# A change to a kernel

A Trainium2 kernel in Tile. Each change is traced through the code before it is run; then its result is given, and at the end why.

## The inputs

The reference program's inputs, by name, type and shape:

~~~text
x: float32 [4, 1024, 512]
cond_1024: float32 [4, 512]
mask_BxS_bf1: bool [4, 1024]
L0_cond_torus_dist: float32 [1, 1024, 1024]
L0_cond_ln1_g: float32 [512]
L0_cond_ln1_b: float32 [512]
L0_cond_Wqkv: float32 [512, 1536]
L0_cond_Wout: float32 [512, 512]
L0_cond_torus_scale: float32 [16]
L0_cond_ln2_g: float32 [512]
L0_cond_ln2_b: float32 [512]
L0_cond_W1: float32 [512, 2048]
L0_cond_b1: float32 [2048]
L0_cond_W2: float32 [2048, 512]
L0_cond_b2: float32 [512]
L0_cond_Wt: float32 [512, 1024]
L0_cond_bt: float32 [1024]
L1_cond_g1: float32 [512]
L1_cond_w_ada1: float32 [1024, 512]
L1_cond_b_ada1: float32 [1024]
L1_cond_w_qkv: float32 [1536, 512]
L1_cond_b_qkv: float32 [1536]
L1_cond_w_proj: float32 [512, 512]
L1_cond_b_proj: float32 [512]
L1_cond_g2: float32 [512]
L1_cond_w_ada2: float32 [1024, 512]
L1_cond_b_ada2: float32 [1024]
L1_cond_w_fc1: float32 [2048, 512]
L1_cond_b_fc1: float32 [2048]
L1_cond_w_fc2: float32 [512, 2048]
L1_cond_b_fc2: float32 [512]
~~~

## The kernel

This version passes the check below. Parts that the changes do not touch are left out, as marked.

~~~python
from contextlib import ExitStack
import concourse.bass as bass
import concourse.tile as tile
from concourse import mybir
from concourse._compat import with_exitstack
from concourse.masks import make_identity
F32 = mybir.dt.float32
BF16 = mybir.dt.bfloat16
U8 = mybir.dt.uint8
AF = mybir.ActivationFunctionType
ALU = mybir.AluOpType
AX = mybir.AxisListType
PSUM = bass.MemoryType.PSUM
DRAM = bass.MemoryType.DRAM
P = 128
B, L, D, H, F = 4, 1024, 512, 16, 2048
HD = D // H
KT = D // P
FT = F // P
LT = L // P
NT = B * LT
NHG = D // P
HPG = H // NHG
QC = 256
NQ = QC // P
EPS = 1e-5
# ... lines 27 to 29 left out
MAGIC = 12582912.0
SCALE = float(HD) ** -0.5
ALL = {
    mybir.EngineType.PE, mybir.EngineType.DVE, mybir.EngineType.Activation, mybir.EngineType.Pool
}
@with_exitstack
def two_blocks(ctx: ExitStack, tc: tile.TileContext, a: dict, out: bass.AP):
    nc = tc.nc
    const = ctx.enter_context(tc.tile_pool(name="const", bufs=1))
    dram = ctx.enter_context(tc.tile_pool(name="dram", bufs=1, space=DRAM))
# ... lines 40 to 43 left out
    def row(pool, name, parts=P):
        v = a[name]
        t = pool.tile([parts, v.shape[0]], F32, name=f"row_{name}")
        nc.scalar.dma_start(t, v.partition_broadcast(parts))
        return t
    ident = const.tile([P, P], F32, name="ident")
    make_identity(nc, ident)
    identb = const.tile([P, P], BF16, name="identb")
    nc.vector.tensor_copy(identb, ident)
    ones = const.tile([P, P], F32, name="ones")
# ... lines 54 to 58 left out
    eps_rms = const.tile([P, 1], F32, name="eps_rms")
    nc.gpsimd.memset(eps_rms, RMS_EPS)
    g1c, b1c = column("L0_cond_ln1_g", KT), column("L0_cond_ln1_b", KT)
    g2c, b2c = column("L0_cond_ln2_g", KT), column("L0_cond_ln2_b", KT)
    btc = column("L0_cond_bt", 2 * KT)
    bf1c = column("L0_cond_b1", FT)
# ... lines 65 to 67 left out
    ada_rows = {
        n: [dram.tile([2, D], F32, name=f"ada{n}_{b}") for b in range(B)] for n in (1, 2)
    }
    squares = const.tile([P, NT], F32, name="squares")
    wf1 = dram.tile([P, KT, F], BF16, name="wf1_q")
    wf2 = dram.tile([P, FT, D], BF16, name="wf2_q")
    x1, x2, x3 = (
        [dram.tile([P, D], F32, name=f"x{n}_{t}") for t in range(NT)] for n in (1, 2, 3)
    )
    def copy(i, o, x):
        if i % 2:
            nc.vector.tensor_copy(o, x)
        else:
            nc.scalar.copy(o, x)
    def norm_stats(small, xs):
        n = len(xs)
        mv = small.tile([P, n, 2], F32, name="mv")
        for i, x in enumerate(xs):
            st = small.tile([P, 6], F32, name="bnst")
            nc.vector.bn_stats(st, x)
            nc.vector.bn_aggr(mv[:, i, :], st)
        rstd = small.tile([P, n], F32, name="rstd")
# ... lines 90 to 161 stand in the diff
        stats, prep, qkv, project = parts
        heads, sums, pt, es, lows, o_tiles, mask, accs = {}, {}, {}, {}, {}, {}, {}, {}
        def start(u, j):
            es[u, j] = begin(u[0], u[1], u[2] * NQ + u[3], j)
        def scores(u, c):
            b, hg, qc, qi = u
            qt = qc * NQ + qi
            if c == 0:
                if qi == 0:
                    sums[b, hg, qc] = small.tile([P, NQ, HPG], F32, name="sums")
                lows[u] = small.tile([P, HPG, 2], F32, name="low")
            qT, kT, _ = heads[b, hg]
            s = [ps_s.tile([P, 512], F32, name="scores", tag="s") for _ in range(HPG)]
            for j in range(HPG):
                rows = slice(j * HD, (j + 1) * HD)
                nc.tensor.matmul(
                    s[j], lhsT=qT[rows, bass.ts(qt, P)], rhs=kT[rows, bass.ts(c, 512)],
                    start=True, stop=mask[b] is None,
# ... lines 180 to 191 left out
        def turn(u, j, h2, engine):
            b, hg, qc, qi = u
            if qi == 0:
                pt[b, hg, qc, j, h2] = pts.tile([P, LT // 2, QC], F32, name="pt", tag=f"pt{h2}")
            tr = ps_mm.tile([P, LT // 2, P], F32, name="tr", tag="mm")
            for k in range(LT // 2):
                nc.tensor.transpose(
                    tr[:, k, :], es[u, j][:, bass.ts(h2 * (LT // 2) + k, P)], ident
                )
            engine(pt[b, hg, qc, j, h2][:, :, bass.ts(qi, P)], tr)
# ... lines 202 to 204 left out
                accs[pair] = ps_acc.tile([P, 2, QC], F32, name="acc", tag="acc")
# ... lines 206 to 243 left out
        nu = L // P
        SL = 8
        n_stats, n_prep, n_qkv, n_proj = pieces
        plan = {}
        def spread(gen, n, first, last):
            slots = [s for s in range(first, last) if s % SL > 5 or (s % 4 and s // SL % 2 == 0)]
            for p in range(n):
                plan.setdefault(slots[p * len(slots) // n], []).append((gen, 1))
            plan.setdefault(last - 1, []).append((gen, 1000))
        def in_turn(*gens):
            gens = list(gens)
            while gens:
                gen = gens.pop(0)
                for free in gen:
                    yield free
                    if free:
                        gens.append(gen)
                        break
        for b in range(B):
            first = b * NHG * nu
# ... lines 264 to 271 stand in the diff
                if b and hg == 1:
                    both = in_turn(project(b - 1, o_tiles), gen)
                    spread(both, n_proj + n_qkv, SL * (at + 2) + 2, SL * (at + nu))
                else:
                    spread(gen, n_qkv, SL * (at + 1), SL * (at + nu))
        end = len(units)
        spread(project(B - 1, o_tiles), n_proj, SL * (end + 2) + 2, SL * (end + nu))
        for gen in (stats(0), prep(0), qkv(0, 0, heads)):
            for _ in gen:
                pass
        mask[0] = masked(0)
        for j in range(HPG):
            start(units[0], j)
        ready = None
        with tc.manual_schedule(engines=ALL):
            for i in range(end + nu):
                now = units[i] if i < end else None
                old = units[i - 1] if 0 < i <= end else None
                pair = units[i - 3][:3] if i % 2 and 3 <= i < end + 3 else None
# ... lines 291 to 329 left out
        nc.scalar.activation(e, e, AF.Exp, bias=low, scale=-1.0, accum_out=total)
    with ExitStack() as st:
        wp = st.enter_context(tc.tile_pool(name="l0w", bufs=1))
        wqkv = wp.tile([P, KT, 3 * D], F32, name="wqkv")
        wout = wp.tile([P, KT, D], F32, name="wout")
        xp = st.enter_context(tc.tile_pool(name="l0x", bufs=5))
# ... lines 336 to 339 left out
        with tc.tile_pool(name="mod", bufs=1) as ap, tc.tile_pool(
# ... lines 341 to 370 left out
        tmp = st.enter_context(tc.tile_pool(name="l0t", bufs=2))
        hp = st.enter_context(tc.tile_pool(name="l0h", bufs=1))
        qkvp = st.enter_context(tc.tile_pool(name="l0qkv", bufs=2))
        dp = st.enter_context(tc.tile_pool(name="l0d", bufs=2))
        sp = st.enter_context(tc.tile_pool(name="l0s", bufs=9))
        pts = st.enter_context(tc.tile_pool(name="l0pt", bufs=6))
        op = st.enter_context(tc.tile_pool(name="l0o", bufs=LT))
        small = st.enter_context(tc.tile_pool(name="l0small", bufs=4))
        ps_s = st.enter_context(tc.tile_pool(name="l0ps_s", bufs=4, space=PSUM))
        ps_mm = st.enter_context(tc.tile_pool(name="l0ps_mm", bufs=3, space=PSUM))
        ps_acc = st.enter_context(tc.tile_pool(name="l0ps_acc", bufs=1, space=PSUM))
        hT, rows = {}, {}
# ... lines 383 to 388 left out
        def stats(b):
            mv = small.tile([P, LT, 2], F32, name="mv")
            for t in range(LT):
                st = small.tile([P, 6], F32, name="bnst")
                nc.vector.bn_stats(st, load_x(b, t))
                nc.vector.bn_aggr(mv[:, t, :], st)
                yield True
            rstd = small.tile([P, LT], F32, name="rstd")
            nc.scalar.activation(rstd, mv[:, :, 1], AF.Sqrt, bias=eps_ln)
            nc.vector.reciprocal(rstd, rstd)
            rows[b] = mv, rstd
            yield True
        def prep(b):
            mv, rstd = rows.pop(b)
            hT[b] = hp.tile([P, KT, L], F32, name="hT")
            xs = []
            for t in range(LT):
                x = load_x(b, t)
                nc.vector.tensor_scalar(
                    x, x, mv[:, t, 0:1], rstd[:, t : t + 1], ALU.subtract, ALU.mult
                )
                xs.append(x)
# ... lines 411 to 416 stand in the diff
                        nc.tensor.transpose(tr[:, i, :], xs[i][:, bass.ts(k, P)], ident)
                    nc.scalar.activation(
                        hT[b][:, k, bass.ts(t // 4, 512)],
                        tr.rearrange("p t q -> p (t q)"),
                        AF.Identity,
                        scale=mod_a[:, k, b : b + 1],
                        bias=mod_b[:, k, b : b + 1],
                    )
                    yield True
                xs = []
        def qkv(b, hg, heads):
            qT = qkvp.tile([P, L], F32, name="qT")
            kT = qkvp.tile([P, L], F32, name="kT")
            v = qkvp.tile([P, LT, P], F32, name="v")
            heads[b, hg] = qT, kT, v
            for half in range(2):
                for n, o in ((0, qT), (1, kT)):
                    mm = ps_mm.tile([P, 512], F32, name="qk_ps", tag="mm")
                    for k in range(KT):
                        nc.tensor.matmul(
                            mm,
                            lhsT=wqkv[:, k, bass.ds(n * D + hg * P, P)],
                            rhs=hT[b][:, k, bass.ts(half, 512)],
                            start=(k == 0),
                            stop=(k == KT - 1),
                        )
                        if k < KT - 1:
                            yield False
                    if n == 0:
                        nc.scalar.mul(o[:, bass.ts(half, 512)], mm, -SCALE)
                    else:
                        nc.vector.tensor_copy(o[:, bass.ts(half, 512)], mm)
                    yield True
                mm = ps_mm.tile([P, 4, P], F32, name="v_ps", tag="mm")
                for i in range(4):
                    for k in range(KT):
                        nc.tensor.matmul(
                            mm[:, i, :],
                            lhsT=hT[b][:, k, bass.ts(half * 4 + i, P)],
                            rhs=wqkv[:, k, bass.ds(2 * D + hg * P, P)],
                            start=(k == 0),
                            stop=(k == KT - 1),
                        )
                    if i < 3:
                        yield False
                nc.scalar.copy(v[:, half * 4 : half * 4 + 4, :], mm)
                yield True
# ... lines 464 to 482 left out
        def project(b, o_tiles):
# ... lines 484 to 491 left out
            oT = turned(0)
            yield True
            for t in range(LT):
                x = load_x(b, t)
                after = turned(t + 1) if t + 1 < LT else None
                yield True
                mm = ps_mm.tile([P, D], F32, name="out_ps", tag="mm")
                for k in range(KT):
                    nc.tensor.matmul(
                        mm, lhsT=oT[:, k, :], rhs=wout[:, k, :],
                        start=(k == 0), stop=(k == KT - 1),
                    )
                    if k == 1:
                        yield False
                nc.vector.tensor_tensor(x, mm, x, ALU.add)
                nc.sync.dma_start(x1[b * LT + t], x)
                oT = after
                yield True
# ... lines 510 to 667 stand in the diff
        nc.gpsimd.tensor_tensor(xn, xn, rows[:, 1, :], ALU.add)
        return xn
    def ada_load(pool, n, b):
        t = pool.tile([P, 2, D], F32, name="ada")
# ... lines 672 to 762 stand in the diff
            return sp.tile([P, L], F32, name="e")
        def half_l1(e, low, c, s):
            nc.vector.tensor_scalar(
                e[:, bass.ts(c, 512)], s, -SCALE, low[:, 0:1] if c else 3.0e38,
                ALU.mult, ALU.min, accum_out=low[:, c : c + 1],
            )
        def project(b, o_tiles):
            oqs, oqTs, deq, xs = {}, {}, {}, {}
# ... lines 771 to 780 stand in the diff
                    for k in range(KT):
                        nc.tensor.matmul(
                            mm, lhsT=oqTs[t - 3][:, k, :], rhs=wp1[:, k, :],
                            start=(k == 0), stop=(k == KT - 1),
                        )
                    x = xs[t - 3]
                    nc.vector.scalar_tensor_tensor(x, mm, deq[t - 3], x, ALU.mult, ALU.add)
                    nc.gpsimd.tensor_tensor(x, x, bp, ALU.add)
                    nc.sync.dma_start(x3[b * LT + t - 3], x)
                if 0 <= t - 4:
                    at = b * LT + t - 4
                    sq = tmp.tile([P, D], F32, name="sq", bufs=1)
                    nc.scalar.activation(
                        sq, xs.pop(t - 4), AF.Square, accum_out=squares[:, at : at + 1]
                    )
                yield True
# ... lines 797 to 803 stand in the diff
        w1 = wp.tile([P, KT, F], BF16, name="wf1")
        w2 = wp.tile([P, FT, D], BF16, name="wf2")
        b1r = row(wp, "L1_cond_b_fc1")
        b2r = row(wp, "L1_cond_b_fc2")
        magic = wp.tile([P, 1], F32, name="magic")
        nc.gpsimd.memset(magic, MAGIC)
        small = st.enter_context(tc.tile_pool(name="f1small", bufs=6))
        ps_h = st.enter_context(tc.tile_pool(name="f1ps_h", bufs=2, space=PSUM))
        ps_tr = st.enter_context(tc.tile_pool(name="f1ps_tr", bufs=2, space=PSUM))
        ps_o = st.enter_context(tc.tile_pool(name="f1ps_o", bufs=2, space=PSUM))
        adap = st.enter_context(tc.tile_pool(name="f1ada", bufs=2))
        tmp = st.enter_context(tc.tile_pool(name="f1t", bufs=3))
        xp = st.enter_context(tc.tile_pool(name="f1x", bufs=LT + 2))
        rows, xs, xns, xqs, xqTs, hs, hqs, hqTs, outs = {}, {}, {}, {}, {}, {}, {}, {}, {}
        HALF = F // 2
        rstd = wp.tile([P, NT], F32, name="rms_f")
        nc.scalar.activation(rstd, squares, AF.Sqrt, bias=eps_rms, scale=1.0 / D)
        nc.vector.reciprocal(rstd, rstd)
        for k in range(KT):
            nc.sync.dma_start(w1[:, k, :], wf1[:, k, :])
        def normed(t):
            if t % LT == 0:
                rows[t // LT] = ada_load(adap, 2, t // LT)
            xs[t] = xp.tile([P, D], F32, name="xr")
            nc.sync.dma_start(xs[t], x3[t])
            xns[t] = modulate(tmp, xs[t], rstd[:, t : t + 1], rows[t // LT])
        def quantised(t):
# ... lines 831 to 837 stand in the diff
            xqs[t] = xq, deq
        def turned(t):
            xq, deq = xqs.pop(t)
            tr = ps_tr.tile([P, KT, P], BF16, name="tr_x", tag="tr")
            for k in range(KT):
                nc.tensor.transpose(tr[:, k, :], xq[:, bass.ts(k, P)], identb)
            xqT = tmp.tile([P, KT, P], BF16, name="xqT")
            nc.scalar.copy(xqT, tr)
            xqTs[t] = xqT, deq
        def hidden(t, half):
            xqT, deq = xqTs[t]
            if half == 0:
                hs[t] = tmp.tile([P, F], F32, name="h")
            mm = ps_h.tile([P, 2, 512], F32, name="h_ps")
            for c in range(2):
                for k in range(KT):
                    nc.tensor.matmul(
                        mm[:, c, :], lhsT=xqT[:, k, :],
                        rhs=w1[:, k, bass.ts(half * 2 + c, 512)],
                        start=(k == 0), stop=(k == KT - 1),
                    )
            h = hs[t][:, bass.ts(half, HALF)]
            nc.vector.scalar_tensor_tensor(
                h, mm.rearrange("p c n -> p (c n)"), deq, b1r[:, bass.ts(half, HALF)],
                ALU.mult, ALU.add,
            )
            nc.scalar.activation(h, h, AF.Gelu)
        def hidden_quantised(t):
# ... lines 866 to 872 stand in the diff
            hqs[t] = hq, deq
        def hidden_turned(t):
            hq, deq = hqs.pop(t)
            hqT = tmp.tile([P, FT, P], BF16, name="hqT")
            for half in range(2):
                tr = ps_tr.tile([P, FT // 2, P], BF16, name="tr_h", tag="tr")
                for k in range(FT // 2):
                    nc.tensor.transpose(
                        tr[:, k, :], hq[:, bass.ts(half * (FT // 2) + k, P)], identb
                    )
                nc.scalar.copy(hqT[:, bass.ts(half, FT // 2), :], tr)
            hqTs[t] = hqT, deq
        def second(t):
            hqT, deq = hqTs.pop(t)
            mm = ps_o.tile([P, D], F32, name="o_ps", tag="o")
            for k in range(FT):
                nc.tensor.matmul(
                    mm, lhsT=hqT[:, k, :], rhs=w2[:, k, :],
                    start=(k == 0), stop=(k == FT - 1),
                )
            outs[t] = mm, deq
# ... lines 894 to 899 left out
        with tc.manual_schedule(engines=ALL):
# ... lines 901 to 953 left out
~~~

## The check

Each version is built for the chip and then run in the instruction-level simulator with its race detector on. The run must end, and the outputs must be finite and agree with the reference within bounds. A version can fail by a data race, a semaphore race, a deadlock, NaN or inf, wrong values, a read of memory that it has not written, or a refusal by the build. The simulator fills memory that was never written with NaN and refuses most reads of bytes that still belong to an earlier tile. Tile gives a tile its slot at its first write; tiles of one tag take their slots in the order in which the code first writes them, while other ready work may be reordered; a deadlock over slots is found when the kernel is built.

## Change 1, to the kernel above

~~~diff
--- before.py
+++ after.py
@@ -90,72 +90,58 @@
         nc.scalar.activation(rstd, mv[:, :, 1], AF.Sqrt, bias=eps_ln)
         nc.vector.reciprocal(rstd, rstd)
         return mv, rstd
-    def quantise(small, src, dst, wmean, keep=1):
-        n = src.shape[0]
-        am = small.tile([n, 1], F32, name="am")
+    def quantise(small, src, dst, wmean, deq):
+        am = small.tile([src.shape[0], 1], F32, name="am")
         nc.vector.tensor_reduce(am, src, AX.X, ALU.max, apply_absolute_value=True)
-        s, deq = factors(small, am, wmean, keep)
+        s = factors(small, am, wmean, deq)
         nc.vector.tensor_scalar(src, src, s, MAGIC, ALU.mult, ALU.add)
         nc.gpsimd.tensor_scalar(dst, src, 1.0, -MAGIC, ALU.mult, ALU.add)
-        return deq
-    def factors(small, am, wmean, keep=1):
+    def factors(small, am, wmean, deq):
         n = am.shape[0]
         nc.vector.tensor_scalar(am, am, EPS, 1.0 / 127.0, ALU.max, ALU.mult)
         s = small.tile([n, 1], F32, name="qs")
         nc.vector.reciprocal(s, am)
-        deq = small.tile([n, 1], F32, name="deq", tag=f"deq_x{keep}", bufs=keep * small.bufs)
         nc.vector.tensor_scalar_mul(deq, am, wmean[:n])
-        return s, deq
-    def ternary(stage, small, psum, name, dsts):
-        src = a[name].rearrange("(t p) n -> p t n", p=P)
-        kt, n = src.shape[1], src.shape[2]
-        w = stage.tile([P, kt, n], F32, name="wstage", tag="wstage")
-        part = small.tile([P, kt], F32, name=f"part_{name}")
-        for t in range(kt):
-            nc.sync.dma_start(w[:, t, :], src[:, t, :])
-        for t in range(kt):
-            nc.vector.tensor_reduce(
-                part[:, t : t + 1], w[:, t, :], AX.X, ALU.add, apply_absolute_value=True
-            )
-        tot = psum.tile([P, kt], F32, name="mm", tag="mm")
-        nc.tensor.matmul(tot, lhsT=ones, rhs=part, start=True, stop=True)
-        mean = const.tile([P, 1], F32, name=f"mean_{name}")
-        nc.vector.tensor_reduce(mean, tot, AX.X, ALU.add)
-        nc.vector.tensor_scalar(mean, mean, 1.0 / (kt * P * n), EPS, ALU.mult, ALU.max)
-        s = small.tile([P, 1], F32, name=f"ws_{name}")
-        nc.vector.reciprocal(s, mean)
-        for t in range(kt):
-            nc.vector.tensor_scalar(w[:, t, :], w[:, t, :], s, 1.0, ALU.mult, ALU.min)
-            nc.vector.tensor_scalar(w[:, t, :], w[:, t, :], -1.0, MAGIC, ALU.max, ALU.add)
-            if t % 2:
-                nc.gpsimd.tensor_scalar(dsts[t], w[:, t, :], 1.0, -MAGIC, ALU.mult, ALU.add)
-            else:
-                nc.scalar.activation(dsts[t], w[:, t, :], AF.Copy, bias=-MAGIC)
-        return mean
-    def ternary_stream(stage, small, psum, src, dst, count):
-        part = small.tile([P, len(src)], F32, name="part_s")
-        for t, view in enumerate(src):
-            w = stage.tile([P, F], F32, name="wpiece")
-            nc.sync.dma_start(w, view)
+        return s
+    def ternary(stage, small, psum, mean, src, dst):
+        shape = list(src[0].shape)
+        size = shape[1] * shape[2]
+        def load(view):
+            w = stage.tile([P, F], F32, name="wpiece")[:, :size]
+            nc.sync.dma_start(w.rearrange("p (m n) -> p m n", m=shape[1]), view)
+            return w
+        part = small.tile([P, len(src)], F32, name="part", tag="part")
+        w = load(src[0])
+        for t in range(len(src)):
+            yield
+            after = load(src[t + 1]) if t + 1 < len(src) else None
             nc.vector.tensor_reduce(
                 part[:, t : t + 1], w, AX.X, ALU.add, apply_absolute_value=True
             )
-        tot = psum.tile([P, len(src)], F32, name="mm", tag="mm")
+            w = after
+        yield
+        tot = psum.tile([P, len(src)], F32, name="tot", tag="mm")
         nc.tensor.matmul(tot, lhsT=ones, rhs=part, start=True, stop=True)
-        mean = const.tile([P, 1], F32, name=f"mean_{count[0]}")
         nc.vector.tensor_reduce(mean, tot, AX.X, ALU.add)
-        nc.vector.tensor_scalar(mean, mean, 1.0 / count[1], EPS, ALU.mult, ALU.max)
-        s = small.tile([P, 1], F32, name="ws_s")
+        nc.vector.tensor_scalar(mean, mean, 1.0 / (len(src) * P * size), EPS, ALU.mult, ALU.max)
+        s = small.tile([P, 1], F32, name="ws", tag="ws")
         nc.vector.reciprocal(s, mean)
-        for view, to in zip(src, dst):
-            w = stage.tile([P, F], F32, name="wpiece")
-            nc.sync.dma_start(w, view)
+        w = load(src[0])
+        for t in range(len(src)):
+            yield
+            after = load(src[t + 1]) if t + 1 < len(src) else None
             nc.vector.tensor_scalar(w, w, s, 1.0, ALU.mult, ALU.min)
             nc.vector.tensor_scalar(w, w, -1.0, MAGIC, ALU.max, ALU.add)
-            q = stage.tile([P, F], BF16, name="wpiece_q")
-            nc.gpsimd.tensor_scalar(q, w, 1.0, -MAGIC, ALU.mult, ALU.add)
-            nc.sync.dma_start(to, q)
-        return mean
+            if isinstance(dst[t], tuple):
+                q = stage.tile([P, F], BF16, name="wpiece_q", bufs=1)[:, :size]
+                nc.gpsimd.tensor_scalar(q, w, 1.0, -MAGIC, ALU.mult, ALU.add)
+                nc.sync.dma_start(dst[t][0], q.rearrange("p (m n) -> p m n", m=shape[1]))
+            else:
+                nc.gpsimd.tensor_scalar(
+                    dst[t], w.rearrange("p (m n) -> p m n", m=shape[1]), 1.0, -MAGIC,
+                    ALU.mult, ALU.add,
+                )
+            w = after
     def attention(pools, parts, softmax, clean, masked, pieces, early):
         small, pts, ots, op, ps_s, ps_mm, ps_acc = pools
         begin, half, exp = softmax
@@ -264,8 +250,8 @@
             if b:
                 at = first - nu
                 spread(stats(b), n_stats, SL * (at - 2 * nu), SL * (at - nu if early else at))
-                spread(prep(b), n_prep, SL * (at - nu if early else at), SL * (at + 3))
-                spread(qkv(b, 0, heads), n_qkv, SL * (at + 3), SL * first)
+                spread(prep(b), n_prep, SL * (at - nu if early else at), SL * (at + 4))
+                spread(qkv(b, 0, heads), n_qkv, SL * (at + 4), SL * first)
             for hg in range(1, NHG):
                 at = first + (hg - 1) * nu
                 gen = qkv(b, hg, heads)
@@ -411,6 +397,8 @@
                 yield True
                 if t % 4 < 3:
                     continue
+                yield True
+                yield True
                 for k in range(KT):
                     tr = ps_mm.tile([P, 4, P], F32, name="tr_x", tag="mm")
                     for i in range(4):
@@ -510,158 +498,15 @@
         attention(
             (small, pts, tmp, op, ps_s, ps_mm, ps_acc), (stats, prep, qkv, project),
             (begin, half_l0, exponentials), clean, masked,
-            (LT + 1, LT + 2 * KT, 24, 1 + 3 * LT), early=False,
+            (LT + 1, LT + 2 * KT + 4, 24, 1 + 3 * LT), early=False,
         )
     w1p = ctx.enter_context(tc.tile_pool(name="l1w", bufs=1))
     wq1 = w1p.tile([P, KT, NHG, 3 * P], BF16, name="wq1")
     wp1 = w1p.tile([P, KT, D], BF16, name="wp1")
-    with ExitStack() as st:
-        wp = st.enter_context(tc.tile_pool(name="f0w", bufs=1))
-        w1 = wp.tile([P, KT, F], F32, name="w1")
-        w2 = wp.tile([P, FT, D], F32, name="w2")
-        hp = st.enter_context(tc.tile_pool(name="f0h", bufs=1))
-        xp = st.enter_context(tc.tile_pool(name="f0x", bufs=9))
-        tmp = st.enter_context(tc.tile_pool(name="f0t", bufs=3))
-        stage = st.enter_context(tc.tile_pool(name="f0st", bufs=1))
-        adap = st.enter_context(tc.tile_pool(name="f0ada", bufs=1))
-        pieces = st.enter_context(tc.tile_pool(name="f0pc", bufs=1))
-        small = st.enter_context(tc.tile_pool(name="f0small", bufs=2))
-        ps_mm = st.enter_context(tc.tile_pool(name="f0ps", bufs=4, space=PSUM))
-        ps_acc = st.enter_context(tc.tile_pool(name="f0ps_acc", bufs=1, space=PSUM))
-        TB = 4
-        b2r = row(wp, "L0_cond_b2")
-        def modulation(n, cqT, c_deq):
-            wb = adap.tile([P, KT, 2 * D], BF16, name="wada")
-            mean = ternary(
-                stage, adap, ps_mm, f"L1_cond_w_ada{n}", [wb[:, k, :] for k in range(KT)]
-            )
-            bias = row(adap, f"L1_cond_b_ada{n}", B)
-            gain = row(adap, f"L1_cond_g{n}", B)
-            deq = adap.tile([B, 1], F32, name="deq_a")
-            nc.vector.tensor_tensor(deq, c_deq, mean[:B], ALU.mult)
-            emb = adap.tile([B, 2, D], F32, name="emb")
-            for half in range(2):
-                e_ps = ps_mm.tile([B, D], F32, name="e_ps", tag="mm")
-                for k in range(KT):
-                    nc.tensor.matmul(
-                        e_ps, lhsT=cqT[:, k, :], rhs=wb[:, k, bass.ts(half, D)],
-                        start=(k == 0), stop=(k == KT - 1),
-                    )
-                nc.vector.scalar_tensor_tensor(
-                    emb[:, half, :], e_ps, deq, bias[:, bass.ts(half, D)], ALU.mult, ALU.add
-                )
-            nc.vector.scalar_tensor_tensor(
-                emb[:, 0, :], emb[:, 0, :], 1.0, gain, ALU.add, ALU.mult
-            )
-            for b in range(B):
-                nc.sync.dma_start(ada_rows[n][b], emb[b : b + 1, :, :])
-        def condition():
-            c = adap.tile([B, D], F32, name="cond")
-            nc.sync.dma_start(c, a["cond_1024"])
-            cq = adap.tile([B, D], BF16, name="cq")
-            one = adap.tile([P, 1], F32, name="one")
-            nc.gpsimd.memset(one, 1.0)
-            c_deq = quantise(adap, c, cq, one)
-            cqT_ps = ps_mm.tile([P, KT, B], BF16, name="cqT_ps", tag="mm")
-            for k in range(KT):
-                nc.tensor.transpose(cqT_ps[:, k, :], cq[:, bass.ts(k, P)], identb[:B, :B])
-            cqT = adap.tile([P, KT, B], BF16, name="cqT")
-            nc.vector.tensor_copy(cqT, cqT_ps)
-            return cqT, c_deq
-        def norm(blk):
-            xs = []
-            for i in range(TB):
-                x = xp.tile([P, D], F32, name="xr")
-                nc.sync.dma_start(x, x1[blk * TB + i])
-                xs.append(x)
-            mv, rstd = norm_stats(small, xs)
-            xh = []
-            for i in range(TB):
-                x = tmp.tile([P, D], F32, name="xh", bufs=5)
-                nc.vector.tensor_scalar(
-                    x, xs[i], mv[:, i, 0:1], rstd[:, i : i + 1], ALU.subtract, ALU.mult
-                )
-                xh.append(x)
-            return xs, xh
-        def turn(xh):
-            hT = hp.tile([P, KT, TB * P], F32, name="hT")
-            for k in range(KT):
-                tr = ps_mm.tile([P, TB, P], F32, name="tr", tag="mm")
-                for i in range(TB):
-                    nc.tensor.transpose(tr[:, i, :], xh[i][:, bass.ts(k, P)], ident)
-                nc.vector.tensor_scalar(
-                    hT[:, k, :], tr.rearrange("p t q -> p (t q)"),
-                    g2c[:, k : k + 1], b2c[:, k : k + 1], ALU.mult, ALU.add,
-                )
-            return hT
-        def ffn(blk, xs, hT):
-            accs = [ps_acc.tile([P, D], F32, name=f"acc{i}") for i in range(TB)]
-            hid = {}
-            for f in range(FT + 1):
-                if f < FT:
-                    mm = ps_mm.tile([P, TB * P], F32, name="h_ps", tag="mm")
-                    for k in range(KT):
-                        nc.tensor.matmul(
-                            mm, lhsT=w1[:, k, bass.ts(f, P)], rhs=hT[:, k, :],
-                            start=(k == 0), stop=(k == KT - 1),
-                        )
-                    hid[f] = tmp.tile([P, TB * P], F32, name="hid")
-                    nc.scalar.activation(
-                        hid[f], mm, AF.Gelu_apprx_tanh, bias=bf1c[:, f : f + 1]
-                    )
-                if f:
-                    g = hid.pop(f - 1)
-                    for i in range(TB):
-                        nc.tensor.matmul(
-                            accs[i], lhsT=g[:, bass.ts(i, P)], rhs=w2[:, f - 1, :],
-                            start=(f == 1), stop=(f == FT),
-                        )
-            for i in range(TB):
-                x = xs[i]
-                nc.vector.tensor_tensor(x, accs[i], x, ALU.add)
-                nc.gpsimd.tensor_tensor(x, x, b2r, ALU.add)
-                nc.sync.dma_start(x2[blk * TB + i], x)
-        xs, xh = norm(0)
-        for k in range(KT):
-            nc.sync.dma_start(w1[:, k, :], a["L0_cond_W1"][bass.ts(k, P), :])
-        for f in range(0, FT, 4):
-            nc.sync.dma_start(
-                w2[:, f : f + 4, :],
-                a["L0_cond_W2"][f * P : (f + 4) * P, :].rearrange("(t p) n -> p t n", p=P),
-            )
-        hT = turn(xh)
-        nblk = NT // TB
-        for blk in range(nblk):
-            xs_now = xs
-            if blk + 1 < nblk:
-                xs, xh = norm(blk + 1)
-            ffn(blk, xs_now, hT)
-            if blk + 1 < nblk:
-                hT = turn(xh)
-            if blk == 0:
-                mean_q = ternary(
-                    stage, small, ps_mm, "w_qkv",
-                    [wq1[:, k].rearrange("p g n -> p (g n)") for k in range(KT)],
-                )
-            if blk == 1:
-                mean_p = ternary(
-                    stage, small, ps_mm, "w_proj", [wp1[:, k, :] for k in range(KT)]
-                )
-            if blk in (2, 3):
-                if blk == 2:
-                    cond = condition()
-                modulation(blk - 1, *cond)
-            if blk == 4:
-                mean_1 = ternary_stream(
-                    pieces, small, ps_mm, [a["w_fc1"][bass.ts(k, P), :] for k in range(KT)],
-                    [wf1[:, k, :] for k in range(KT)], ("fc1", D * F),
-                )
-            if blk == 5:
-                w_fc2 = a["w_fc2"].rearrange("(t p) n -> p t n", p=P)
-                mean_2 = ternary_stream(
-                    pieces, small, ps_mm, [w_fc2[:, bass.ts(k, KT), :] for k in range(KT)],
-                    [wf2[:, bass.ts(k, KT), :] for k in range(KT)], ("fc2", D * F),
-                )
+    mv2 = w1p.tile([P, NT, 2], F32, name="mv2")
+    rms2 = w1p.tile([P, NT], F32, name="rms2")
+    means = {n: w1p.tile([P, 1], F32, name=f"mean_{n}") for n in ("q", "p", "a1", "a2", 1, 2)}
+    xqT, deqs = {}, {}
     def modulate(pool, x, rstd, rows):
         xn = pool.tile([P, D], F32, name="xn")
         nc.vector.scalar_tensor_tensor(xn, x, rstd, rows[:, 0, :], ALU.mult, ALU.mult)
@@ -672,91 +517,266 @@
         for i in range(2):
             nc.sync.dma_start(t[:, i, :], ada_rows[n][b][i].partition_broadcast(P))
         return t
+    def row_scale(b, n):
+        at = slice(b * LT, (b + n) * LT)
+        mean, r = mv2[:, at, 0], rms2[:, at]
+        nc.vector.tensor_tensor(r, mean, mean, ALU.mult)
+        nc.vector.tensor_tensor(r, r, mv2[:, at, 1], ALU.add)
+        nc.scalar.activation(r, r, AF.Sqrt, bias=eps_rms)
+        nc.vector.reciprocal(r, r)
+    def turn_bf16(psum, q, dst):
+        tr = psum.tile([P, KT, P], BF16, name="tr_q", tag="mm")
+        for k in range(KT):
+            nc.tensor.transpose(tr[:, k, :], q[:, bass.ts(k, P)], identb)
+        nc.scalar.copy(dst, tr)
+    def quantised_input(b, pools):
+        adap, xp, tmp, small, psum, home = pools
+        rows = ada_load(adap, 1, b)
+        xqT[b] = home.tile([P, KT, L], BF16, name="xqT")
+        deqs[b] = w1p.tile([P, LT], F32, name="deqs", bufs=2)
+        xns, xqs = {}, {}
+        for t in range(LT + 4):
+            if t < LT:
+                at = b * LT + t
+                x = xp.tile([P, D], F32, name="xr")
+                nc.sync.dma_start(x, x2[at])
+                xns[t] = modulate(tmp, x, rms2[:, at : at + 1], rows)
+            if 0 <= t - 2 < LT:
+                xqs[t - 2] = tmp.tile([P, D], BF16, name="xq")
+                quantise(
+                    small, xns.pop(t - 2), xqs[t - 2], means["q"], deqs[b][:, t - 2 : t - 1]
+                )
+            if 0 <= t - 4 < LT:
+                turn_bf16(psum, xqs.pop(t - 4), xqT[b][:, :, bass.ts(t - 4, P)])
+            yield True
+    TB = 4
     with ExitStack() as st:
+        wp = st.enter_context(tc.tile_pool(name="f0w", bufs=1))
+        w1 = wp.tile([P, KT, F], F32, name="w1")
+        w2 = wp.tile([P, FT, D], F32, name="w2")
+        hp = st.enter_context(tc.tile_pool(name="f0h", bufs=2))
+        xp = st.enter_context(tc.tile_pool(name="f0x", bufs=2 * TB))
+        xin = st.enter_context(tc.tile_pool(name="f0xin", bufs=2))
+        tmp = st.enter_context(tc.tile_pool(name="f0t", bufs=3))
+        stage = st.enter_context(tc.tile_pool(name="f0st", bufs=2))
+        adap = st.enter_context(tc.tile_pool(name="f0ada", bufs=1))
+        small = st.enter_context(tc.tile_pool(name="f0small", bufs=2))
+        ps_mm = st.enter_context(tc.tile_pool(name="f0ps", bufs=4, space=PSUM))
+        ps_acc = st.enter_context(tc.tile_pool(name="f0ps_acc", bufs=1, space=PSUM))
+        b2r = row(wp, "L0_cond_b2")
+        def groups(name, m):
+            view = a[name].rearrange("(t p) n -> p t n", p=P)
+            return [view[:, bass.ts(t, m), :] for t in range(view.shape[1] // m)]
+        def modulation(n, cqT, c_deq):
+            wb = adap.tile([P, KT, 2 * D], BF16, name="wada")
+            yield from ternary(
+                stage, small, ps_mm, means[f"a{n}"], groups(f"L1_cond_w_ada{n}", 2),
+                [wb[:, bass.ts(t, 2), :] for t in range(2)],
+            )
+            bias = row(adap, f"L1_cond_b_ada{n}", B)
+            gain = row(adap, f"L1_cond_g{n}", B)
+            deq = adap.tile([B, 1], F32, name="deq_a")
+            nc.vector.tensor_tensor(deq, c_deq, means[f"a{n}"][:B], ALU.mult)
+            emb = adap.tile([B, 2, D], F32, name="emb")
+            yield
+            for half in range(2):
+                yield
+                e_ps = ps_mm.tile([B, D], F32, name="e_ps", tag="mm")
+                for k in range(KT):
+                    nc.tensor.matmul(
+                        e_ps, lhsT=cqT[:, k, :], rhs=wb[:, k, bass.ts(half, D)],
+                        start=(k == 0), stop=(k == KT - 1),
+                    )
+                nc.vector.scalar_tensor_tensor(
+                    emb[:, half, :], e_ps, deq, bias[:, bass.ts(half, D)], ALU.mult, ALU.add
+                )
+            nc.vector.scalar_tensor_tensor(
+                emb[:, 0, :], emb[:, 0, :], 1.0, gain, ALU.add, ALU.mult
+            )
+            for b in range(B):
+                nc.sync.dma_start(ada_rows[n][b], emb[b : b + 1, :, :])
+        def beside():
+            yield from ternary(
+                stage, small, ps_mm, means["q"], groups("w_qkv", 1),
+                [wq1[:, k].rearrange("p g n -> p (g n)").unsqueeze(1) for k in range(KT)],
+            )
+            c = adap.tile([B, D], F32, name="cond")
+            nc.sync.dma_start(c, a["cond_1024"])
+            one = adap.tile([P, 1], F32, name="one")
+            nc.gpsimd.memset(one, 1.0)
+            yield
+            cq = adap.tile([B, D], BF16, name="cq")
+            c_deq = adap.tile([B, 1], F32, name="c_deq")
+            quantise(small, c, cq, one, c_deq)
+            yield
+            cqT_ps = ps_mm.tile([P, KT, B], BF16, name="cqT_ps", tag="mm")
+            for k in range(KT):
+                nc.tensor.transpose(cqT_ps[:, k, :], cq[:, bass.ts(k, P)], identb[:B, :B])
+            cqT = adap.tile([P, KT, B], BF16, name="cqT")
+            nc.vector.tensor_copy(cqT, cqT_ps)
+            for n in (1, 2):
+                yield from modulation(n, cqT, c_deq)
+            yield from ternary(
+                stage, small, ps_mm, means["p"], groups("w_proj", 4), [wp1],
+            )
+            for n, m, w in ((1, 1, wf1), (2, 4, wf2)):
+                yield from ternary(
+                    stage, small, ps_mm, means[n], groups(f"w_fc{n}", m),
+                    [(w[:, bass.ts(t, m), :], None) for t in range(KT)],
+                )
+            yield
+            row_scale(0, 1)
+            yield from quantised_input(0, (adap, xin, tmp, small, ps_mm, w1p))
+        def norm(blk):
+            xs = []
+            for i in range(TB):
+                x = xp.tile([P, D], F32, name="xr")
+                nc.sync.dma_start(x, x1[blk * TB + i])
+                xs.append(x)
+            mv, rstd = norm_stats(small, xs)
+            xh = []
+            for i in range(TB):
+                x = tmp.tile([P, D], F32, name="xh", bufs=4)
+                nc.vector.tensor_scalar(
+                    x, xs[i], mv[:, i, 0:1], rstd[:, i : i + 1], ALU.subtract, ALU.mult
+                )
+                xh.append(x)
+            return xs, xh
+        def turn(xh, hT, k):
+            tr = ps_mm.tile([P, TB, P], F32, name="tr", tag="mm")
+            for i in range(TB):
+                nc.tensor.transpose(tr[:, i, :], xh[i][:, bass.ts(k, P)], ident)
+            nc.vector.tensor_scalar(
+                hT[:, k, :], tr.rearrange("p t q -> p (t q)"),
+                g2c[:, k : k + 1], b2c[:, k : k + 1], ALU.mult, ALU.add,
+            )
+        def first(hT, hid, f):
+            mm = ps_mm.tile([P, TB * P], F32, name="h_ps", tag="mm")
+            for k in range(KT):
+                nc.tensor.matmul(
+                    mm, lhsT=w1[:, k, bass.ts(f, P)], rhs=hT[:, k, :],
+                    start=(k == 0), stop=(k == KT - 1),
+                )
+            hid[f] = tmp.tile([P, TB * P], F32, name="hid")
+            nc.scalar.activation(hid[f], mm, AF.Gelu_apprx_tanh, bias=bf1c[:, f : f + 1])
+        def second(accs, hid, f):
+            g = hid.pop(f)
+            for i in range(TB):
+                nc.tensor.matmul(
+                    accs[i], lhsT=g[:, bass.ts(i, P)], rhs=w2[:, f, :],
+                    start=(f == 0), stop=(f == FT - 1),
+                )
+        def finish(blk, xs, accs):
+            for i in range(TB):
+                x = xs[i]
+                nc.vector.tensor_tensor(x, accs[i], x, ALU.add)
+                nc.gpsimd.tensor_tensor(x, x, b2r, ALU.add)
+                nc.sync.dma_start(x2[blk * TB + i], x)
+        def measure(blk, xs):
+            for i in range(TB):
+                bn = small.tile([P, 6], F32, name="bnst")
+                nc.vector.bn_stats(bn, xs[i])
+                nc.vector.bn_aggr(mv2[:, blk * TB + i, :], bn)
+        nblk = NT // TB
+        xs, xh = norm(0)
+        for k in range(KT):
+            nc.sync.dma_start(w1[:, k, :], a["L0_cond_W1"][bass.ts(k, P), :])
+        for f in range(0, FT, 4):
+            nc.sync.dma_start(
+                w2[:, f : f + 4, :],
+                a["L0_cond_W2"][f * P : (f + 4) * P, :].rearrange("(t p) n -> p t n", p=P),
+            )
+        hT = hp.tile([P, KT, TB * P], F32, name="hT")
+        for k in range(KT):
+            turn(xh, hT, k)
+        work = beside()
+        with tc.manual_schedule(engines=ALL):
+            hid, done = {}, None
+            for blk in range(nblk):
+                accs = [ps_acc.tile([P, D], F32, name=f"acc{i}") for i in range(TB)]
+                for f in range(FT):
+                    first(hT, hid, f)
+                    if f:
+                        second(accs, hid, f - 1)
+                    if f == 2 and done:
+                        measure(*done)
+                    if f == 4 and blk + 1 < nblk:
+                        xs_next, xh = norm(blk + 1)
+                        hT_next = hp.tile([P, KT, TB * P], F32, name="hT")
+                    if 8 <= f < 8 + KT and blk + 1 < nblk:
+                        turn(xh, hT_next, f - 8)
+                    if blk or f > 2:
+                        next(work, None)
+                second(accs, hid, FT - 1)
+                finish(blk, xs, accs)
+                done = blk, xs
+                if blk + 1 < nblk:
+                    xs, hT = xs_next, hT_next
+            measure(*done)
+            for _ in work:
+                pass
+    with ExitStack() as st:
+        sp = st.enter_context(tc.tile_pool(name="a1s", bufs=9))
+        pts = st.enter_context(tc.tile_pool(name="a1pt", bufs=6))
+        qkvp = st.enter_context(tc.tile_pool(name="a1qkv", bufs=2))
+        hp = st.enter_context(tc.tile_pool(name="a1h", bufs=1))
         cp = st.enter_context(tc.tile_pool(name="a1c", bufs=1))
         bq = row(cp, "b_qkv")
         bp = row(cp, "L1_cond_b_proj")
-        adap = st.enter_context(tc.tile_pool(name="a1ada", bufs=2))
+        adap = st.enter_context(tc.tile_pool(name="a1ada", bufs=1))
         tmp = st.enter_context(tc.tile_pool(name="a1t", bufs=3))
-        hp = st.enter_context(tc.tile_pool(name="a1h", bufs=2))
-        qkvp = st.enter_context(tc.tile_pool(name="a1qkv", bufs=2))
         xp = st.enter_context(tc.tile_pool(name="a1x", bufs=5))
-        sp = st.enter_context(tc.tile_pool(name="a1s", bufs=9))
-        pts = st.enter_context(tc.tile_pool(name="a1pt", bufs=6))
         op = st.enter_context(tc.tile_pool(name="a1o", bufs=LT))
         small = st.enter_context(tc.tile_pool(name="a1small", bufs=4))
         ps_s = st.enter_context(tc.tile_pool(name="a1ps_s", bufs=4, space=PSUM))
         ps_mm = st.enter_context(tc.tile_pool(name="a1ps_mm", bufs=3, space=PSUM))
         ps_acc = st.enter_context(tc.tile_pool(name="a1ps_acc", bufs=1, space=PSUM))
-        xqT, deqs, rms = {}, {}, {}
         def load_x2(b, t):
             x = xp.tile([P, D], F32, name="xr")
             nc.sync.dma_start(x, x2[b * LT + t])
             return x
-        def turn_bf16(i, q, dst):
-            tr = ps_mm.tile([P, KT, P], BF16, name="tr_q", tag="mm")
-            for k in range(KT):
-                nc.tensor.transpose(tr[:, k, :], q[:, bass.ts(k, P)], identb)
-            copy(i, dst, tr)
+        row_scale(1, B - 1)
         def stats(b):
-            rstd = small.tile([P, LT], F32, name="rms")
-            for t in range(LT):
-                sq = tmp.tile([P, D], F32, name="sq", bufs=1)
-                nc.scalar.activation(
-                    sq, load_x2(b, t), AF.Square, accum_out=rstd[:, t : t + 1]
-                )
-                yield True
-            nc.scalar.activation(rstd, rstd, AF.Sqrt, bias=eps_rms, scale=1.0 / D)
-            nc.vector.reciprocal(rstd, rstd)
-            rms[b] = rstd
-            yield True
+            return iter(())
         def prep(b):
-            rstd = rms.pop(b)
-            rows = ada_load(adap, 1, b)
-            xqT[b] = hp.tile([P, KT, L], BF16, name="xqT")
-            deqs[b] = []
-            xns, xqs = {}, {}
-            for t in range(LT + 4):
-                if t < LT:
-                    xns[t] = modulate(tmp, load_x2(b, t), rstd[:, t : t + 1], rows)
-                if 0 <= t - 2 < LT:
-                    xqs[t - 2] = tmp.tile([P, D], BF16, name="xq")
-                    deqs[b].append(
-                        quantise(small, xns.pop(t - 2), xqs[t - 2], mean_q, keep=4)
-                    )
-                if 0 <= t - 4 < LT:
-                    turn_bf16(0, xqs.pop(t - 4), xqT[b][:, :, bass.ts(t - 4, P)])
-                yield True
+            home = hp if b % 2 else w1p
+            return quantised_input(b, (adap, xp, tmp, small, ps_mm, home)) if b else iter(())
         def qkv(b, hg, heads):
             qkT = qkvp.tile([P, 2, L], F32, name="qkT")
             v = qkvp.tile([P, LT, P], F32, name="v")
             heads[b, hg] = qkT[:, 0, :], qkT[:, 1, :], v
             cols = bq[:, bass.ts(hg, 3 * P)]
-            for pair in range(LT // 2):
-                qk = tmp.tile([P, 2, 2 * P], F32, name="qk", bufs=2)
-                for i in range(2):
-                    t = pair * 2 + i
-                    mm = ps_mm.tile([P, 3 * P], F32, name="qkv_ps", tag="mm")
-                    for k in range(KT):
-                        nc.tensor.matmul(
-                            mm, lhsT=xqT[b][:, k, bass.ts(t, P)], rhs=wq1[:, k, hg, :],
-                            start=(k == 0), stop=(k == KT - 1),
+            qks = {}
+            for pair in range(LT // 2 + 1):
+                if pair < LT // 2:
+                    qk = qks[pair] = tmp.tile([P, 2, 2 * P], F32, name="qk", bufs=2)
+                    for i in range(2):
+                        t = pair * 2 + i
+                        mm = ps_mm.tile([P, 3 * P], F32, name="qkv_ps", tag="mm")
+                        for k in range(KT):
+                            nc.tensor.matmul(
+                                mm, lhsT=xqT[b][:, k, bass.ts(t, P)], rhs=wq1[:, k, hg, :],
+                                start=(k == 0), stop=(k == KT - 1),
+                            )
+                        deq = deqs[b][:, t : t + 1]
+                        nc.vector.scalar_tensor_tensor(
+                            qk[:, i, :], mm[:, : 2 * P], deq, cols[:, : 2 * P],
+                            ALU.mult, ALU.add,
                         )
-                    nc.vector.scalar_tensor_tensor(
-                        qk[:, i, :], mm[:, : 2 * P], deqs[b][t], cols[:, : 2 * P],
-                        ALU.mult, ALU.add,
-                    )
-                    nc.vector.scalar_tensor_tensor(
-                        v[:, t, :], mm[:, 2 * P :], deqs[b][t], cols[:, 2 * P :],
-                        ALU.mult, ALU.add,
-                    )
-                    yield True
+                        nc.vector.scalar_tensor_tensor(
+                            v[:, t, :], mm[:, 2 * P :], deq, cols[:, 2 * P :],
+                            ALU.mult, ALU.add,
+                        )
+                        yield True
+                if pair == 0:
+                    continue
+                qk = qks.pop(pair - 1)
                 tr = ps_mm.tile([P, 2, 2, P], F32, name="tr_qk", tag="mm")
                 for n in range(2):
                     for i in range(2):
                         nc.tensor.transpose(tr[:, n, i, :], qk[:, i, bass.ts(n, P)], ident)
                 nc.scalar.copy(
-                    qkT[:, :, bass.ts(pair, 2 * P)], tr.rearrange("p n i q -> p n (i q)")
+                    qkT[:, :, bass.ts(pair - 1, 2 * P)], tr.rearrange("p n i q -> p n (i q)")
                 )
                 yield True
         def begin(b, hg, qt, j):
@@ -771,10 +791,11 @@
             for t in range(LT + 4):
                 if t < LT:
                     oqs[t] = tmp.tile([P, D], BF16, name="xq")
-                    deq[t] = quantise(small, o_tiles.pop((b, t)), oqs[t], mean_p)
+                    deq[t] = small.tile([P, 1], F32, name="deq")
+                    quantise(small, o_tiles.pop((b, t)), oqs[t], means["p"], deq[t])
                 if 0 <= t - 1 < LT:
                     oqTs[t - 1] = tmp.tile([P, KT, P], BF16, name="oqT")
-                    turn_bf16(0, oqs.pop(t - 1), oqTs[t - 1])
+                    turn_bf16(ps_mm, oqs.pop(t - 1), oqTs[t - 1])
                     xs[t - 1] = load_x2(b, t - 1)
                 if 0 <= t - 3 < LT:
                     mm = ps_mm.tile([P, D], F32, name="out_ps", tag="mm")
@@ -797,7 +818,7 @@
         attention(
             (small, pts, tmp, op, ps_s, ps_mm, ps_acc), (stats, prep, qkv, project),
             (begin, half_l1, exponentials), nc.scalar.copy, lambda b: None,
-            (LT + 1, LT + 4, 12, LT + 4), early=True,
+            (0, LT + 4, 12, LT + 4), early=True,
         )
     with ExitStack() as st:
         wp = st.enter_context(tc.tile_pool(name="f1w", bufs=1))
@@ -831,7 +852,8 @@
             xn = xns.pop(t)
             am = small.tile([P, 1], F32, name="am")
             nc.vector.tensor_reduce(am, xn, AX.X, ALU.max, apply_absolute_value=True)
-            s, deq = factors(small, am, mean_1)
+            deq = small.tile([P, 1], F32, name="deq_x")
+            s = factors(small, am, means[1], deq)
             nc.scalar.activation(xn, xn, AF.Identity, bias=magic, scale=s)
             xq = tmp.tile([P, D], BF16, name="xq")
             nc.scalar.activation(xq, xn, AF.Copy, bias=-MAGIC)
@@ -866,7 +888,8 @@
             h = hs.pop(t)
             am = small.tile([P, 1], F32, name="am")
             nc.vector.tensor_reduce(am, h, AX.X, ALU.max, apply_absolute_value=True)
-            s, deq = factors(small, am, mean_2)
+            deq = small.tile([P, 1], F32, name="deq_h")
+            s = factors(small, am, means[2], deq)
             nc.gpsimd.tensor_scalar(h, h, s, MAGIC, ALU.mult, ALU.add)
             hq = tmp.tile([P, F], BF16, name="hq")
             nc.gpsimd.tensor_scalar(hq, h, 1.0, -MAGIC, ALU.mult, ALU.add)
~~~

### Trace

1. The diff, in order.
- `quantise`/`factors` take a caller's `deq`. `ternary` and `ternary_stream` become one generator over `wpiece` (pool bufs 2) and `wpiece_q` (bufs 1).
- `attention` moves the prep/qkv boundary from `at + 3` to `at + 4`.
- Layer 0 `prep` gains two yields per group of four tiles, and `n_prep` gains 4.
- `w1p` gains `mv2`, `rms2`, six means, `xqT` (bufs 1) and `deqs` (bufs 2).
- `row_scale` and `quantised_input` are new, and `turn_bf16` moves out of the a1 block.
- The f0 block becomes a manual schedule with `beside()` interleaved. `f0h` is 2, `f0x` 8, `f0xin` 2, `xh` 4.
- The a1 block loses `stats`, alternates the home of `xqT`, delays the q/k transposes by one pair, and has `a1ada` 1.
- f1 uses `deq_x` and `deq_h`.

2. `wpiece` slots. Can a load need a slot whose reader comes later? `w = load(src[0])` takes slot 0; t=0 loads piece 1 into slot 1 and then reads slot 0. At t=1 piece 2 needs slot 0, whose reduce has already been written. At the last t `after` is None, so the second pass starts with nothing live. Two slots are enough. `wpiece_q` is one slot: Pool writes it, a DMA reads it, and the next Pool write waits for that DMA, which depends on nothing later.

3. Shapes. w_qkv views are [128,1,1536], size 1536; the destination `wq1[:, k]` flattened and unsqueezed is [128,1,1536]. Ada views are [128,2,1024] against `wb[:, bass.ts(t, 2), :]`. w_proj has one view [128,4,512] against `wp1`. fc1 is [128,1,2048] and fc2 [128,4,512], four of each. Every size is at most F = 2048. The divisor `len(src) * P * size` is 4·128·1536 for qkv and 4·128·2048 = D·F for fc1 and fc2, the old counts. The conversions run on Pool from SBUF to SBUF or via `q` to DRAM, so Pool never touches PSUM.

4. Does `row_scale(0, 1)` run before `mv2` for tiles 0 to 7 exists? Yields in `beside`: qkv 9, condition 2 (11), two modulations of 5+1+2 = 8 (27), proj 3 (30), fc1 9 (39), fc2 9 (48), one more (49). `row_scale` runs in call 50. Block 0 makes 13 calls (f 3 to 15), and later blocks 16: 13, 29, 45. Call 50 is block 3, f=4. `measure` of block 1 ran in block 2 at f=2. The data and `x2[0..7]` are therefore written first, as are the ada rows and `means["q"]`. Twelve further steps end in block 3, and `for _ in work` drains any rest.

5. f0 main loop slots.
- `xr`: at f=4 `norm(blk + 1)` takes four of eight. Block blk holds four, and block blk−1 was last read by `measure` at f=2 and by its stores.
- `xh`: four written at f=4, read at f=8 to 11, and the previous four were finished a block earlier.
- `hT`: `hT_next` is first written at f=8; the slot's former tile was last read at f=15 of blk−1.
- `hid`: two live of three.
- The accumulators restart at `second(…, 0)`, emitted at f=1, after `finish` of the previous block reads them.
- `measure` after `finish` sees the summed `x`, which is the value stored in `x2`.

6. PSUM in f0: four `mm` banks and four `acc` banks make eight. `e_ps`, `tot`, `cqT_ps`, `tr_q`, `tr` and `h_ps` are each evacuated before any yield, so no slot is held over a foreign request. Each accumulation group owns its bank, so a `first_mm` clearing a whole bank × quadrant (the Trainium skill, PSUM page) harms no other open group.

7. `quantised_input` with `tmp` bufs 3. Iteration t writes `xn[t]`, and `xn[t-3]` was quantised in iteration t−1, so three are live. `xq[t-2]` needs the slot of `xq[t-5]`, turned at t−1. `xin` is read at once. `deqs` columns are written before qkv reads them.

8. f0 space, bytes per partition. w1+w2+b2r 67584; hT 16384; f0x 16384; xin 4096; tmp 8192+6144+6144+3072 = 23552; stage 20480; adap 8192+8192+4096+4096+2048+1024+4096+128 = 31872; small about 448. That is 180800. `w1p` is 12288+4096+8192+640 = 25216. Total 206016, against about 208 KiB usable (the Trainium skill, SBUF page: 224 less 16 KiB). That leaves about 6,800 for `const`, some of whose lines are left out.
The old a1 block bounds it: e 36864, pt 49152, qkv 24576, xqT 16384, bq and bp 8192, ada 8192, tmp at least 18432, x 10240, o 16384 make at least 188416, plus 16384 of weights = at least 204800. That leaves at most about 8,000 for `const` and `small`. `small` held at least am, qs, sums, low, rms at four slots and deq at 16 and 4, 1280 in all. So `const` is at most about 6,750, under about 6,800, and it now loses the mean tiles. It fits, narrowly by this bound.

9. New a1 space: `ada` falls by 4096 and one `xqT` moves to `w1p`, so the sum falls by a few KiB. f1 has far more room.

10. a1 lifetimes. `xqT[0]` and `xqT[2]` share the `w1p` slot. `qkv(0, 3)` ends by unit 24, and `prep(2)` starts at unit 48. `xqT[1]` and `xqT[3]` share `a1h` in the same way, and `deqs` has two slots with the same ages. `row_scale(1, B - 1)` covers columns 8 to 31 before any `prep(b)`, and column 0 to 7 came from step 4. With var + mean², the result equals the mean square that the removed `Square` pass gave.

11. a1 qkv yields: 2 + 3·3 + 1 = 12, matching the constant. `qk` bufs 2: pair p is written while p−1 is unread, two live; p−2 was transposed in trip p−1. `stats` returns `iter(())` with n = 0: the list of slots is still non-empty, and only the drain entry is planned. The drain code is left out, but other generators are already exhausted through it.

12. `project` deq: live t, t−1, t−2, t−3, four slots of `small`. The slot of t−4 was read in iteration t−1. It closes exactly. In f1, `deq_x` and `deq_h` each have six slots where one tag had six.

13. Layer 0 `prep`: 8 + 4 + 8 = 20 yields = LT + 2·KT + 4. Four `xs` held over the extra yields leave one of five slots; `project` runs in another quarter of the batch. `qkv(b, 0)` starts after the `SL * (at + 4) - 1` drain, so `hT` is complete.

14. DRAM: `ada_rows`, `wf1`, `wf2` and `x2` are tracked tiles, so the loads wait for the stores' completion.

15. Weighing. No read precedes its writer and no slot request precedes its release. The riskiest new access is the first read of `rms2` by `quantised_input` inside f0; the count in step 4 places it after `if f == 2 and done: measure(*done)` of block 2. The remaining doubt is f0 space and builder acceptance of forms such as `unsqueeze(1)`. The forecast is a pass.

Verdict before the run: it passes the check (chance of passing: 77 in 100).

### Result

The version passed the check. It also gave the right result on a Trainium2 chip.

## Why change 1 passed

A near version read memory that it had not written, or went out of bounds:

~~~text
RuntimeError: Attempt to read data for sbuf tensor mv2_17712 (id: 1697) accessed memory that's potentially conflicting with
  - wqkv_201 (line 319, id: 22)
~~~

From that version to this one:

~~~diff
--- before.py
+++ after.py
@@ -617,7 +617,4 @@
             for n in (1, 2):
                 yield from modulation(n, cqT, c_deq)
-            yield
-            row_scale(0, 1)
-            yield from quantised_input(0, (adap, xin, tmp, small, ps_mm, w1p))
             yield from ternary(
                 stage, small, ps_mm, means["p"], groups("w_proj", 4), [wp1],
@@ -628,4 +625,7 @@
                     [(w[:, bass.ts(t, m), :], None) for t in range(KT)],
                 )
+            yield
+            row_scale(0, 1)
+            yield from quantised_input(0, (adap, xin, tmp, small, ps_mm, w1p))
         def norm(blk):
             xs = []
~~~

The change could most easily have broken at the first read of `mv2` by `row_scale(0, 1)`. That call reads columns 0 to 7, which `measure` writes for blocks 0 and 1. Block 1 is measured only in block 2, at `if f == 2 and done`. In the manual schedule the order comes from how many times `next(work, None)` is called.

In this version `row_scale(0, 1)` stands after both modulations, `w_proj`, `w_fc1` and `w_fc2`. That is 9 + 2 + 16 + 3 + 9 + 9 + 1 = 49 yields, so it runs in call 50. Block 0 makes 13 calls and each later block 16, so call 50 falls in block 3 at f=4, after both measurements.

In the near version it stood directly after the modulations, behind 27 + 1 = 28 yields. It ran in call 29, block 1 at f=15. Only block 0 had been measured, and `mv2[:, 4:8]` was unwritten. The message names a read of `mv2_17712` that meets bytes still owned by `wqkv_201`, which fits this exactly. The moved lines are the only difference.

The deciding rule comes from the code and the check's statement: a tile's columns must be written before they are read, and in this schedule the emitted order settles it.

The trace in hindsight. The forecast was right. Step 4 decided it: 49 yields, call 50, block 3 at f=4, and `measure` of block 1 in block 2 at f=2. The recount agrees. Step 15 named as the riskiest the read of `rms2` by `quantised_input`, which directly follows this read of `mv2` by `row_scale(0, 1)` and rests on the same count. Step 8 rested partly on left-out lines: its bound for `const` came from the old block's printed tiles. Step 11 guessed at the unseen drain code for the empty `stats` generator. The pass settles both open doubts of step 15, that f0 fits and that the builder accepts `unsqueeze(1)`.

To carry over. When work is moved into a generator stepped beside a manually scheduled loop, count the yields before each read of a shared tile and compare that call with the iteration that writes the last column read.
